# A change to a kernel

A Trainium2 kernel in raw Bass. Each change is traced through the code before it is run; then its result is given, and at the end why.

## The reference

~~~python
import numpy as np
import jax
import jax.numpy as jnp
def _softmax(x, axis=-1):
    return jax.nn.softmax(x, axis=axis)
def _gelu(x):
    return jax.nn.gelu(x, approximate=True)
def _silu(x):
    return jax.nn.silu(x)
def _sigmoid(x):
    return jax.nn.sigmoid(x)
def _layernorm(x, axis=-1, eps=1e-05):
    m = jnp.mean(x, axis=axis, keepdims=True)
    v = jnp.var(x, axis=axis, keepdims=True)
    return (x - m) / jnp.sqrt(v + eps)
def _scatter_add(tgt, idx, src, axis=0):
    return tgt.at[idx].add(src)
def _segment_sum(src, seg, n):
    return jax.ops.segment_sum(src, seg, n)
kernel_name = 'mk_rec_standalone_d1_rec_r8_7e6605'
def setup_inputs(seed: int=0):
    np.random.seed(seed)
    _w = jnp.asarray
    def _rec_inputs():
        import jax
        import jax.numpy as jnp
        _rk = jax.random.key(seed)
        r_emb_inputs = 7.22013e-05 + 1.00017 * jax.random.normal(jax.random.fold_in(_rk, 1), (2048, 16, 256), jnp.float32)
        return r_emb_inputs
    r_emb_inputs = _rec_inputs()
    def _L0_rec_setup():
        import jax, jax.numpy as jnp
        import numpy as np
        NUM_FIELDS = 16
        EMBED = 256
        BATCH = 256
        NUM_PAIRS = NUM_FIELDS * (NUM_FIELDS - 1) // 2
        key = jax.random.key(seed)
        k1, k2, k3 = jax.random.split(key, 3)
        emb_inputs = jax.random.normal(k1, (BATCH, NUM_FIELDS, EMBED), dtype=jnp.float32)
        bound = 1.0 / np.sqrt(NUM_PAIRS)
        weight = jax.random.uniform(k2, (NUM_PAIRS, EMBED, EMBED), dtype=jnp.float32, minval=-bound, maxval=bound)
        bias = jax.random.uniform(k3, (NUM_PAIRS, EMBED), dtype=jnp.float32, minval=-bound, maxval=bound)
        return {'emb_inputs': emb_inputs, 'weight': weight, 'bias': bias}
    _L0_rec_all = _L0_rec_setup()
    _L0_rec_in = {k: v for k, v in _L0_rec_all.items() if k in ('weight', 'bias')}
    del _L0_rec_all
    return {'r_emb_inputs': r_emb_inputs, 'L0_rec_weight': _L0_rec_in['weight'], 'L0_rec_bias': _L0_rec_in['bias']}
def reference(r_emb_inputs, L0_rec_weight, L0_rec_bias):
    import jax
    import jax.numpy as jnp
    def _L0_rec_ref(emb_inputs, weight, bias):
        import jax, jax.numpy as jnp
        import numpy as np
        NUM_FIELDS = 16
        EMBED = 256
        BATCH = 256
        NUM_PAIRS = NUM_FIELDS * (NUM_FIELDS - 1) // 2
        row_idx, col_idx = np.triu_indices(NUM_FIELDS, k=1)
        p = emb_inputs[:, row_idx]
        q = emb_inputs[:, col_idx]
        out = jnp.einsum('bpe,pef->bpf', p, weight) * q + bias
        return out
    y = _L0_rec_ref(r_emb_inputs, L0_rec_weight, L0_rec_bias)
    return y
_drawn_inputs = setup_inputs
def setup_inputs(seed=0):
    import zlib
    import numpy as np
    out = dict(_drawn_inputs(seed))
    spreads = {}
    factors = {}
    for name, (base, spread) in spreads.items():
        noise = np.random.default_rng([zlib.crc32(name.encode()), seed]).standard_normal(out[name].shape)
        drawn = base * np.exp(spread * noise) if base else spread * noise
        out[name] = jnp.asarray(drawn.astype(out[name].dtype))
    for name, factor in factors.items():
        out[name] = (out[name] * factor).astype(out[name].dtype)
    return out
~~~

## The kernel

This version passes the check below.

~~~python
from contextlib import ExitStack
import concourse.bass as bass
from concourse import mybir
F32 = mybir.dt.float32
F32R = mybir.dt.float32r
ALU = mybir.AluOpType
ACTF = mybir.ActivationFunctionType
P = 128
FIELDS = 16
EMBED = 256
BATCH = 2048
PAIRS = FIELDS * (FIELDS - 1) // 2
BLOCKS = 2
COLS = BATCH // BLOCKS
CHUNKS = EMBED // P
BANK = 512
TILES = COLS // BANK
SLOTS = 4
STAGES = 6
WBUFS = 3
HI, LO = 0, 1
ROWS = FIELDS - 1
class Unit:
    def __init__(self, n, blk, pair, i, j, row):
        self.n, self.blk, self.pair, self.i, self.j, self.row = n, blk, pair, i, j, row
        self.first = j == i + 1
def all_units():
    units = []
    for blk in range(BLOCKS):
        pair = 0
        for i in range(ROWS):
            for j in range(i + 1, FIELDS):
                units.append(Unit(len(units), blk, pair, i, j, ROWS * blk + i))
                pair += 1
    return units
UNITS = all_units()
FIRST_OF_ROW = [u.n for u in UNITS if u.first]
LAST_OF_ROW = [n - 1 for n in FIRST_OF_ROW[1:]] + [len(UNITS) - 1]
OUTS = CHUNKS * len(UNITS)
def interaction_kernel(nc, xt, wt, bt, out):
    with ExitStack() as ctx:
        def sbuf(name, shape, dtype):
            return ctx.enter_context(nc.sbuf_tensor(name, shape, dtype))
        def sem(name):
            return ctx.enter_context(nc.semaphore(name))
        fields = sbuf("fields", [P, FIELDS, CHUNKS, COLS], F32)
        x_split = sbuf("x_split", [P, 2, 2, CHUNKS, COLS], F32R)
        w_raw = sbuf("w_raw", [P, WBUFS, CHUNKS, EMBED], F32)
        w_split = sbuf("w_split", [P, WBUFS, 2, CHUNKS, EMBED], F32R)
        biases = sbuf("biases", [P, PAIRS * CHUNKS], F32)
        staged = sbuf("staged", [P, STAGES, COLS], F32)
        sums = ctx.enter_context(nc.psum_tensor("sums", [P, SLOTS, COLS], F32))
        field_landed = [sem(f"field_landed_{f}") for f in range(FIELDS)]
        first_landed = [sem(f"first_landed_{t}") for t in range(TILES)]
        w_landed = [sem(f"w_landed_{b}") for b in range(WBUFS)]
        bias_landed = sem("bias_landed")
        w_hi_ready = sem("w_hi_ready")
        w_lo_ready = sem("w_lo_ready")
        x_hi_ready = sem("x_hi_ready")
        x_lo_ready = sem("x_lo_ready")
        matmul_done = sem("matmul_done")
        multiplied = sem("multiplied")
        biased = sem("biased")
        stored = [sem(f"stored_{s}") for s in range(STAGES)]
        x_cols = xt.rearrange("n (c p) b -> p n c b", p=P)
        out_cols = out.rearrange("n (c p) b -> p n c b", p=P)
        def tile(t):
            return slice(BANK * t, BANK * (t + 1))
        def block_cols(blk):
            return slice(COLS * blk, COLS * (blk + 1))
        block = ctx.enter_context(nc.Block())
        @block.sync
        def _(sp):
            def load_weights(n):
                if n >= WBUFS:
                    sp.wait_ge(w_lo_ready, n - WBUFS + 1)
                sp.dma_start(w_raw[:, n % WBUFS], wt[:, UNITS[n].pair]).then_inc(w_landed[n % WBUFS], 16)
            def load_field(blk, f):
                if blk == 1:
                    if f < ROWS:
                        sp.wait_ge(x_lo_ready, TILES * (f + 1))
                    if f > 0:
                        last = LAST_OF_ROW[f - 1] if f < ROWS else LAST_OF_ROW[ROWS - 1]
                        first_use = [u.n for u in UNITS if u.blk == 0 and u.j == f][-1]
                        sp.wait_ge(multiplied, CHUNKS * (first_use + 1))
                sp.dma_start(fields[:, f], x_cols[:, f, :, block_cols(blk)]).then_inc(field_landed[f], 16)
            def store(n):
                for m in range(CHUNKS):
                    o = CHUNKS * n + m
                    sp.wait_ge(biased, o + 1)
                    u = UNITS[n]
                    sp.dma_start(out_cols[:, u.pair, m, block_cols(u.blk)], staged[:, o % STAGES]
                                 ).then_inc(stored[o % STAGES], 16)
            load_weights(0)
            for t in range(TILES):
                sp.dma_start(fields[:, 0, :, tile(t)], x_cols[:, 0, :, tile(t)]).then_inc(first_landed[t], 16)
            load_field(0, 1)
            sp.dma_start(biases[:], bt).then_inc(bias_landed, 16)
            load_weights(1)
            load_field(0, 2)
            load_weights(2)
            load_field(0, 3)
            for u in UNITS:
                n = u.n
                if n + WBUFS < len(UNITS):
                    load_weights(n + WBUFS)
                if u.blk == 0 and u.i == 0 and u.j + 3 < FIELDS:
                    load_field(0, u.j + 3)
                if u.blk == 0 and u.first and u.i >= 1:
                    load_field(1, u.i - 1)
                if u.blk == 1 and n == len(UNITS) // BLOCKS:
                    load_field(1, ROWS - 1)
                    load_field(1, ROWS)
                store(n)
            for s in range(STAGES):
                sp.wait_ge(stored[s], 16 * len(range(s, OUTS, STAGES)))
        @block.tensor
        def _(pe):
            for u in UNITS:
                pe.wait_ge(w_hi_ready, u.n + 1)
                pe.wait_ge(w_lo_ready, u.n + 1)
                for m in range(CHUNKS):
                    o = CHUNKS * u.n + m
                    if o >= SLOTS:
                        pe.wait_ge(multiplied, o - SLOTS + 1)
                    for t in range(TILES):
                        if u.first and m == 0:
                            pe.wait_ge(x_hi_ready, TILES * u.row + t + 1)
                            pe.wait_ge(x_lo_ready, TILES * u.row + t + 1)
                        for c in range(CHUNKS):
                            for w, x in ((HI, HI), (HI, LO), (LO, HI)):
                                mm = pe.matmul(sums[:, o % SLOTS, tile(t)],
                                               w_split[:, u.n % WBUFS, w, c, P * m:P * (m + 1)],
                                               x_split[:, u.row % 2, x, c, tile(t)],
                                               start=(c == 0 and w == HI and x == HI),
                                               stop=(c == CHUNKS - 1 and w == LO))
                    mm.then_inc(matmul_done, 1)
        @block.scalar
        def _(act):
            def split_weights(n):
                act.wait_ge(w_landed[n % WBUFS], 16 * (n // WBUFS + 1))
                if n >= WBUFS:
                    act.wait_ge(matmul_done, CHUNKS * (n - WBUFS + 1))
                nc.scalar.copy(w_split[:, n % WBUFS, HI], w_raw[:, n % WBUFS]).then_inc(w_hi_ready, 1)
            def split_row(row):
                blk, i = divmod(row, ROWS)
                if row >= 2:
                    act.wait_ge(matmul_done, CHUNKS * (LAST_OF_ROW[row - 2] + 1))
                if row > 0:
                    act.wait_ge(field_landed[i], 16 * blk + (16 if i > 0 else 0))
                for t in range(TILES):
                    if row == 0:
                        act.wait_ge(first_landed[t], 16)
                    nc.scalar.copy(x_split[:, row % 2, HI, :, tile(t)], fields[:, i, :, tile(t)]
                                   ).then_inc(x_hi_ready, 1)
            split_weights(0)
            split_row(0)
            split_weights(1)
            act.wait_ge(bias_landed, 16)
            for u in UNITS:
                if u.n + 2 < len(UNITS):
                    split_weights(u.n + 2)
                if u.first and u.row + 1 < BLOCKS * ROWS:
                    split_row(u.row + 1)
                for m in range(CHUNKS):
                    o = CHUNKS * u.n + m
                    column = CHUNKS * u.pair + m
                    act.wait_ge(multiplied, o + 1)
                    nc.scalar.activation(staged[:, o % STAGES], staged[:, o % STAGES], ACTF.Identity,
                                         bias=biases[:, column:column + 1]).then_inc(biased, 1)
        @block.vector
        def _(dve):
            def split_weights(n):
                dve.wait_ge(w_hi_ready, n + 1)
                nc.vector.tensor_tensor(w_split[:, n % WBUFS, LO], w_raw[:, n % WBUFS],
                                        w_split[:, n % WBUFS, HI].bitcast(F32), ALU.subtract
                                        ).then_inc(w_lo_ready, 1)
            def split_row(row):
                i = row % ROWS
                for t in range(TILES):
                    dve.wait_ge(x_hi_ready, TILES * row + t + 1)
                    nc.vector.tensor_tensor(x_split[:, row % 2, LO, :, tile(t)], fields[:, i, :, tile(t)],
                                            x_split[:, row % 2, HI, :, tile(t)].bitcast(F32), ALU.subtract
                                            ).then_inc(x_lo_ready, 1)
            split_weights(0)
            split_row(0)
            split_weights(1)
            for u in UNITS:
                if u.n + 2 < len(UNITS):
                    split_weights(u.n + 2)
                if u.first and u.row + 1 < BLOCKS * ROWS:
                    split_row(u.row + 1)
                dve.wait_ge(field_landed[u.j], 16 * (u.blk + 1))
                for m in range(CHUNKS):
                    o = CHUNKS * u.n + m
                    dve.wait_ge(matmul_done, o + 1)
                    if o >= STAGES:
                        dve.wait_ge(stored[o % STAGES], 16 * (o // STAGES))
                    nc.vector.tensor_tensor(staged[:, o % STAGES], sums[:, o % SLOTS], fields[:, u.j, m],
                                            ALU.mult).then_inc(multiplied, 1)
def kernel(r_emb_inputs, L0_rec_weight, L0_rec_bias):
    import numpy as np
    import concourse.bacc as bacc
    from concourse.bass_utils import run_bass_kernel_spmd
    x = np.asarray(r_emb_inputs)
    w = np.asarray(L0_rec_weight)
    b = np.asarray(L0_rec_bias)
    arrays = {
        "xt": np.ascontiguousarray(x.transpose(1, 2, 0)),
        "wt": np.ascontiguousarray(w.reshape(PAIRS, CHUNKS, P, EMBED).transpose(2, 0, 1, 3)),
        "bt": np.ascontiguousarray(b.reshape(PAIRS * CHUNKS, P).T),
    }
    nc = bacc.Bacc("TRN2", target_bir_lowering=False, num_devices=1)
    aps = [nc.dram_tensor(name, a.shape, F32, kind="ExternalInput").ap() for name, a in arrays.items()]
    out = nc.dram_tensor("out", (PAIRS, EMBED, BATCH), F32, kind="ExternalOutput").ap()
    interaction_kernel(nc, *aps, out)
    result = run_bass_kernel_spmd(nc, [arrays], core_ids=[0]).results[0]["out"]
    return np.ascontiguousarray(result.transpose(2, 0, 1))
~~~

## The check

Each version is built for the chip and then run in the instruction-level simulator with its race detector on. The run must end, and the outputs must be finite and agree with the reference within bounds. A version can fail by a data race, a semaphore race, a deadlock, NaN or inf, wrong values, a read of memory that it has not written, or a refusal by the build. The simulator fills memory that was never written with NaN and refuses most reads of bytes that still belong to an earlier tile. The race detector takes semaphore waits and drains, with what follows from them, as order. Queue order serves between TensorE's matmuls and transposes, except in the row-tile case below; on another engine it does not order a compute instruction's write after an earlier compute instruction's read, whatever the distance. It also counts as data races, when nothing orders them, two engines on one PSUM bank and 32-partition quadrant, reads included; two matmuls from different row tiles of one tiling mode into one bank and quadrant; and two Pool instructions in which different Q7 cores both read or both write the same 16 partitions, the cores being counted from each operand's start partition. A wait on an engine's compute instruction covers its earlier compute instructions. Most reads of SBUF or PSUM bytes last written under another tensor's name are refused, padding included.

## Change 1, to the kernel above

~~~diff
--- before.py
+++ after.py
@@ -21,22 +21,28 @@
 HI, LO = 0, 1
 ROWS = FIELDS - 1
 class Unit:
-    def __init__(self, n, blk, pair, i, j, row):
-        self.n, self.blk, self.pair, self.i, self.j, self.row = n, blk, pair, i, j, row
-        self.first = j == i + 1
+    def __init__(self, n, blk, i, j, row):
+        self.n, self.blk, self.i, self.j, self.row = n, blk, i, j, row
+        self.pair = i * (2 * FIELDS - 1 - i) // 2 + j - i - 1
+        self.first = j == FIELDS - 1
+def row_field(row):
+    return ROWS - 1 - row % ROWS
 def all_units():
     units = []
-    for blk in range(BLOCKS):
-        pair = 0
-        for i in range(ROWS):
-            for j in range(i + 1, FIELDS):
-                units.append(Unit(len(units), blk, pair, i, j, ROWS * blk + i))
-                pair += 1
+    for row in range(BLOCKS * ROWS):
+        i = row_field(row)
+        for j in range(FIELDS - 1, i, -1):
+            units.append(Unit(len(units), row // ROWS, i, j, row))
     return units
 UNITS = all_units()
 FIRST_OF_ROW = [u.n for u in UNITS if u.first]
 LAST_OF_ROW = [n - 1 for n in FIRST_OF_ROW[1:]] + [len(UNITS) - 1]
+LAST_USE = {u.j: u.n for u in UNITS if u.blk == 0}
 OUTS = CHUNKS * len(UNITS)
+def pieces(o):
+    if o < OUTS - 1:
+        return [(o, slice(0, COLS))]
+    return [(o + t, slice(BANK * t, BANK * (t + 1))) for t in range(TILES)]
 def interaction_kernel(nc, xt, wt, bt, out):
     with ExitStack() as ctx:
         def sbuf(name, shape, dtype):
@@ -76,44 +82,42 @@
                     sp.wait_ge(w_lo_ready, n - WBUFS + 1)
                 sp.dma_start(w_raw[:, n % WBUFS], wt[:, UNITS[n].pair]).then_inc(w_landed[n % WBUFS], 16)
             def load_field(blk, f):
-                if blk == 1:
-                    if f < ROWS:
-                        sp.wait_ge(x_lo_ready, TILES * (f + 1))
-                    if f > 0:
-                        last = LAST_OF_ROW[f - 1] if f < ROWS else LAST_OF_ROW[ROWS - 1]
-                        first_use = [u.n for u in UNITS if u.blk == 0 and u.j == f][-1]
-                        sp.wait_ge(multiplied, CHUNKS * (first_use + 1))
+                if blk == 1 and f > 0:
+                    sp.wait_ge(multiplied, CHUNKS * (LAST_USE[f] + 1))
+                if blk == 1 and f == 0:
+                    sp.wait_ge(x_lo_ready, TILES * ROWS)
                 sp.dma_start(fields[:, f], x_cols[:, f, :, block_cols(blk)]).then_inc(field_landed[f], 16)
             def store(n):
+                u = UNITS[n]
                 for m in range(CHUNKS):
                     o = CHUNKS * n + m
-                    sp.wait_ge(biased, o + 1)
-                    u = UNITS[n]
-                    sp.dma_start(out_cols[:, u.pair, m, block_cols(u.blk)], staged[:, o % STAGES]
-                                 ).then_inc(stored[o % STAGES], 16)
+                    for piece, cols in pieces(o):
+                        sp.wait_ge(biased, piece + 1)
+                        sp.dma_start(out_cols[:, u.pair, m, block_cols(u.blk)][:, cols], staged[:, o % STAGES, cols]
+                                     ).then_inc(stored[o % STAGES], 16)
             load_weights(0)
             for t in range(TILES):
-                sp.dma_start(fields[:, 0, :, tile(t)], x_cols[:, 0, :, tile(t)]).then_inc(first_landed[t], 16)
-            load_field(0, 1)
+                sp.dma_start(fields[:, ROWS - 1, :, tile(t)], x_cols[:, ROWS - 1, :, tile(t)]
+                             ).then_inc(first_landed[t], 16)
+            load_weights(1)
+            load_field(0, ROWS)
+            load_field(0, ROWS - 2)
             sp.dma_start(biases[:], bt).then_inc(bias_landed, 16)
-            load_weights(1)
-            load_field(0, 2)
             load_weights(2)
-            load_field(0, 3)
             for u in UNITS:
                 n = u.n
+                if u.blk == 0 and u.first and u.i >= 2:
+                    load_field(0, u.i - 2)
                 if n + WBUFS < len(UNITS):
                     load_weights(n + WBUFS)
-                if u.blk == 0 and u.i == 0 and u.j + 3 < FIELDS:
-                    load_field(0, u.j + 3)
-                if u.blk == 0 and u.first and u.i >= 1:
-                    load_field(1, u.i - 1)
-                if u.blk == 1 and n == len(UNITS) // BLOCKS:
-                    load_field(1, ROWS - 1)
-                    load_field(1, ROWS)
                 store(n)
+                if u.blk == 0 and u.i == 0:
+                    load_field(1, u.j)
+                if u.blk == 0 and u.i == 0 and u.j == 1:
+                    load_field(1, 0)
             for s in range(STAGES):
-                sp.wait_ge(stored[s], 16 * len(range(s, OUTS, STAGES)))
+                stores = sum(len(pieces(o)) for o in range(s, OUTS, STAGES))
+                sp.wait_ge(stored[s], 16 * stores)
         @block.tensor
         def _(pe):
             for u in UNITS:
@@ -134,7 +138,8 @@
                                                x_split[:, u.row % 2, x, c, tile(t)],
                                                start=(c == 0 and w == HI and x == HI),
                                                stop=(c == CHUNKS - 1 and w == LO))
-                    mm.then_inc(matmul_done, 1)
+                        if t == TILES - 1 or len(pieces(o)) > 1:
+                            mm.then_inc(matmul_done, 1)
         @block.scalar
         def _(act):
             def split_weights(n):
@@ -143,11 +148,11 @@
                     act.wait_ge(matmul_done, CHUNKS * (n - WBUFS + 1))
                 nc.scalar.copy(w_split[:, n % WBUFS, HI], w_raw[:, n % WBUFS]).then_inc(w_hi_ready, 1)
             def split_row(row):
-                blk, i = divmod(row, ROWS)
+                blk, i = row // ROWS, row_field(row)
                 if row >= 2:
                     act.wait_ge(matmul_done, CHUNKS * (LAST_OF_ROW[row - 2] + 1))
                 if row > 0:
-                    act.wait_ge(field_landed[i], 16 * blk + (16 if i > 0 else 0))
+                    act.wait_ge(field_landed[i], 16 * (blk + 1) if i < ROWS - 1 else 16)
                 for t in range(TILES):
                     if row == 0:
                         act.wait_ge(first_landed[t], 16)
@@ -165,9 +170,10 @@
                 for m in range(CHUNKS):
                     o = CHUNKS * u.n + m
                     column = CHUNKS * u.pair + m
-                    act.wait_ge(multiplied, o + 1)
-                    nc.scalar.activation(staged[:, o % STAGES], staged[:, o % STAGES], ACTF.Identity,
-                                         bias=biases[:, column:column + 1]).then_inc(biased, 1)
+                    for piece, cols in pieces(o):
+                        act.wait_ge(multiplied, piece + 1)
+                        nc.scalar.activation(staged[:, o % STAGES, cols], staged[:, o % STAGES, cols], ACTF.Identity,
+                                             bias=biases[:, column:column + 1]).then_inc(biased, 1)
         @block.vector
         def _(dve):
             def split_weights(n):
@@ -176,7 +182,7 @@
                                         w_split[:, n % WBUFS, HI].bitcast(F32), ALU.subtract
                                         ).then_inc(w_lo_ready, 1)
             def split_row(row):
-                i = row % ROWS
+                i = row_field(row)
                 for t in range(TILES):
                     dve.wait_ge(x_hi_ready, TILES * row + t + 1)
                     nc.vector.tensor_tensor(x_split[:, row % 2, LO, :, tile(t)], fields[:, i, :, tile(t)],
@@ -190,14 +196,15 @@
                     split_weights(u.n + 2)
                 if u.first and u.row + 1 < BLOCKS * ROWS:
                     split_row(u.row + 1)
-                dve.wait_ge(field_landed[u.j], 16 * (u.blk + 1))
+                dve.wait_ge(field_landed[u.j], 16 * (u.blk + 1) if u.j != ROWS - 1 else 16 * u.blk)
                 for m in range(CHUNKS):
                     o = CHUNKS * u.n + m
-                    dve.wait_ge(matmul_done, o + 1)
                     if o >= STAGES:
                         dve.wait_ge(stored[o % STAGES], 16 * (o // STAGES))
-                    nc.vector.tensor_tensor(staged[:, o % STAGES], sums[:, o % SLOTS], fields[:, u.j, m],
-                                            ALU.mult).then_inc(multiplied, 1)
+                    for piece, cols in pieces(o):
+                        dve.wait_ge(matmul_done, piece + 1)
+                        nc.vector.tensor_tensor(staged[:, o % STAGES, cols], sums[:, o % SLOTS, cols],
+                                                fields[:, u.j, m, cols], ALU.mult).then_inc(multiplied, 1)
 def kernel(r_emb_inputs, L0_rec_weight, L0_rec_bias):
     import numpy as np
     import concourse.bacc as bacc
~~~

### Trace

1. The hunks in order.
   - `Unit`: `pair` is computed from i and j, and `first` becomes `j == FIELDS - 1`.
   - `row_field`, `all_units`: rows run i = 14 down to 0 and j = 15 down to i+1. `LAST_USE` and `pieces` are new.
   - `load_field`: the block 1 waits are on `multiplied` (f > 0) or `x_lo_ready` (f = 0).
   - `store`: goes by pieces, touching `biased` and `stored`.
   - Sync prologue and loop: field 14 arrives on `first_landed`. Block 1 loads come after `store(n)` when i = 0. The final `stored` counts change.
   - PE: `matmul_done` is incremented per tile for the last output.
   - ACT: `split_row` takes `row_field` and new `field_landed` values; the activation goes by pieces.
   - DVE: `split_row` field, the `field_landed[u.j]` values, the multiply by pieces, and the order of the `stored` and `matmul_done` waits.

2. Pair index. `i * (31 - i) // 2 + j - i - 1`: (0,1) gives 0, (0,15) gives 14, (1,2) gives 15, (14,15) gives 14*17/2 = 119. This agrees with the triu order over 120 pairs. Weights, biases and output columns all use `u.pair`, so reordering the units leaves the values in place.

3. Rows and numbers. Row r of block 0 has i = 14 - r and r + 1 units. Row 0 is n = 0; row 1 is n = 1, 2; row 14 starts at 0+1+...+14 = 105 with j = 15 and ends at n = 119 with j = 1. `FIRST_OF_ROW` catches each row's j = 15 unit. `LAST_USE[15]` = 105, `LAST_USE[14]` = 106, `LAST_USE[1]` = 119.

4. Prologue. Are fields present for the first trips? Field 14 comes in two tiles on `first_landed`, which ACT's `split_row(0)` waits for. Fields 15 and 13 are loaded next, on `field_landed`. ACT at n = 0 runs `split_row(1)` (field 13): `wait_ge(field_landed[13], 16)`, met by the prologue load. Sync at n = 0 loads field 12 before `store(0)`, and ACT at n = 1 runs `split_row(2)` needing field 12. It is issued without depending on that row, so the start advances.

5. A middle trip. At the first unit of row r, ACT needs field 13 - r. Sync issued that load at the first unit of row r - 1, where `u.i - 2` = 13 - r, ahead of its store. For r = 13 the field is 0, issued at i = 2. Every block 0 row split is therefore fed.

6. Does DVE read field 14 unordered in block 0? Its wait is `16 * u.blk` = 0, which holds nothing. However, DVE's own `split_row(0)` waited `x_hi_ready` 1 and 2, and ACT issued each copy after `first_landed[t]` reached 16. Both tiles are thus ordered before any multiply by field 14.

7. Who increments `field_landed[14]`? In block 0, `load_field(0, ...)` is called for 15 and 13 in the prologue and for `u.i - 2` = 12 down to 0 in the loop; never 14. The only increment is `load_field(1, 14)`, which sync reaches after `store(106)`, the unit with i = 0 and j = 14. It also needs `multiplied` >= 2 * 107 = 214.

8. The block boundary. What does ACT wait for at n = 105? That unit is first in row 14, and row + 1 = 15 < 30, so `split_row(15)` runs ahead of the activations of unit 105. `row_field(15)` = 14, blk = 1. The `matmul_done` wait is 2 * (`LAST_OF_ROW[13]` + 1) = 210, reachable because outputs 0 to 209 precede it. Then `act.wait_ge(field_landed[i], 16 * (blk + 1) if i < ROWS - 1 else 16)` asks `field_landed[14]` for 16.

9. Can sync issue that load? Before it, sync must finish `store(105)`: `wait_ge(biased, 211)` and then 212. `biased` comes only from ACT's activations. ACT stands in front of the activations for outputs 210 and 211, so `biased` stays at 210. Sync stops in `store(105)`, before even `load_field(1, 15)`.

10. Could DVE release anything? At n = 105 DVE also runs `split_row(15)` before its multiplies: `dve.wait_ge(x_hi_ready, 31)`. ACT has given 30 (15 rows, 2 tiles). DVE stops there and `multiplied` stays at 210. PE can compute outputs 210 to 213 in its four slots and then waits for `multiplied` 211. The weights for n = 107 were split before the row on both engines, so nothing else is pending that could move ACT.

11. Is the cycle avoidable by timing? Each step is program order on one instruction stream: the ACT activation of output 210 is behind the wait on `field_landed[14]`; that increment is behind sync's wait on `biased` 211; and `biased` 211 is that activation. The second demand, `multiplied` >= 214 against DVE's blocked multiply, closes a separate loop too. Neither depends on DMA speed or engine speed.

12. Does an earlier fault show before n = 105? Weight buffers: `load_weights(n + 3)` still waits `w_lo_ready` n + 1, and DVE's subtract follows ACT's copy through `w_hi_ready`. `x_split` reuse is held by `matmul_done` for row - 2, and DVE follows through `x_hi_ready`. `staged` reuse is held by `stored[o % 6]` at 16 * (o // 6). PSUM slots, two 2 KiB banks each, are held by `multiplied` o - 3 and `matmul_done` o + 1. These orders pass through the new numbering unchanged.

13. The last-output pieces, briefly. o = 479 gives pieces 479 and 480; PE increments `matmul_done` to 480 and 481, and DVE reads tile 0's bank while PE writes tile 1's bank. The Trainium skill's PSUM page lets different banks be accessed together. Slot 5 counts 81 stores. No count disagrees, although the run would not get there.

14. Forecast. The one fault found is the circle at the block boundary: ACT's early split of block 1's field 14 needs a load that sync places behind unit 106's stores, which need ACT and DVE past unit 105. It arises on every schedule, with no race or bad read found ahead of it. The run is expected to hang at unit 105.

Verdict before the run: it deadlocks (chance of passing: 3 in 100).

### Result

The version deadlocked.

~~~text
DeadlockException: Deadlock detected!
simulate(): machine quiescent with 46 timeline(s) still parked — deadlock:
  core 0 I-11194: parked on SemWait { wait: SyncWait { sync_type: semaphore, id: 124, ant_name: Some("x_hi_ready"), wait_mode: sem_ge_imm, wait_value: Some(31), wait_reg: None }, receive_overhead_ns: 7 }
  core 0 I-12477: parked on SemWait { wait: SyncWait { sync_type: semaphore, id: 96, ant_name: Some("barrier_Pool_Activation_PE_DVE_SP_gather"), wait_mode: sem_ge_imm, wait_value: Some(4), wait_reg: None }, receive_overhead_ns: 8 }
  core 0 I-4604: parked on SemWait { wait: SyncWait { sync_type: semaphore, id: 127, ant_name: Some("multiplied"), wait_mode: sem_ge_imm, wait_value: Some(211), wait_reg: None }, receive_overhead_ns: 29 }
[cut]
~~~

## Trying a fix

Steps 8 to 10 found it: `x_hi_ready` 31 is DVE's wait in `split_row(15)`, and `multiplied` 211 is likely PE's for output 214. The message is cut. The repair here moves both engines' `split_row(15)` behind unit 106, keeping the field's reuse wait.

~~~diff
--- before.py
+++ after.py
@@ -26,4 +26,5 @@
         self.pair = i * (2 * FIELDS - 1 - i) // 2 + j - i - 1
         self.first = j == FIELDS - 1
+        self.split_next = j == (FIELDS // 2 if row == ROWS - 1 else FIELDS - 1)
 def row_field(row):
     return ROWS - 1 - row % ROWS
@@ -166,5 +167,5 @@
                 if u.n + 2 < len(UNITS):
                     split_weights(u.n + 2)
-                if u.first and u.row + 1 < BLOCKS * ROWS:
+                if u.split_next and u.row + 1 < BLOCKS * ROWS:
                     split_row(u.row + 1)
                 for m in range(CHUNKS):
@@ -195,5 +196,5 @@
                 if u.n + 2 < len(UNITS):
                     split_weights(u.n + 2)
-                if u.first and u.row + 1 < BLOCKS * ROWS:
+                if u.split_next and u.row + 1 < BLOCKS * ROWS:
                     split_row(u.row + 1)
                 dve.wait_ge(field_landed[u.j], 16 * (u.blk + 1) if u.j != ROWS - 1 else 16 * u.blk)
~~~

Row 14 now splits row 15 at j = 8, unit 112, on ACT and DVE alike. By then `store(106)` can finish and sync can issue `load_field(1, 14)`. Unit 120 still finds its split issued ahead, and the next row's field 13 is loaded after `store(107)`. Each split still runs once, in row order, so the counts hold. The remaining risk is block 1 and the two-piece last output, which the hang kept from running; their counts agree. Chance of passing: 91 in 100.

The patched version passed the check.

The pass confirms that row 15's split, issued at unit 112 on both engines, cures the circle, and that block 1 and the last output's two pieces finish without a reported race; the patched version was not run on a chip. The reversed order and the pieces stay. Given up is some lead: the split could have been issued from unit 107 on.

## Why change 1 failed

The rule is that a prefetch may wait for a load only if the load's own waits, and the waits ahead of it on the engine that issues it, can all be met without work that stands behind the prefetch in program order, directly or through another engine. It follows from each engine taking its instructions in order.

In the kernel before the change row 15 was field 0, which sync loaded at the first unit with i = 1, long before the split and ahead of that unit's store.

The cycle lies in the code's semaphore waits and each engine's program order, so a chip would hang too (not run); the Trainium skill's page on debugging hangs lists an unsatisfiable set of semaphore waits as a cause.

The trace in hindsight. The forecast before the run was right, and steps 8 to 10 decided it. The result bears out step 11's claim that the circle closes, and step 12's that nothing earlier stopped the run. Step 13's split of the last output was not reached in the failing run; the patched version keeps those lines and passed the check.

To carry over. When a change reverses a loop order and moves loads behind stores, take each prefetch, those at the block boundary included, and check that neither the load it waits for nor anything queued ahead of that load needs work that the prefetching engine issues later, directly or through another engine.
